# A change to a kernel

A Trainium2 kernel in Tile for eight cores. Each change is traced through the code before it is run; then its result is given, and at the end why.

## The inputs

From the reference program:

~~~python
kernel_name = 'mk_early_fusion_d1_tok_img768_r4_27a20b'
~~~

The reference program's inputs, by name, type and shape, before any split over the cores:

~~~text
x: bfloat16 [16, 3, 112, 112]
txt: bfloat16 [16, 128, 192]
L0_tok_W: bfloat16 [768, 192]
L0_tok_b: bfloat16 [192]
L0_tok_cls_token: bfloat16 [1, 1, 192]
L0_attn_w_qkv: bfloat16 [576, 192]
L0_attn_b_qkv: bfloat16 [576]
L0_attn_w_out: bfloat16 [192, 192]
L0_attn_b_out: bfloat16 [192]
L0_ffn_router_w: bfloat16 [8, 192]
L0_ffn_probe_w: bfloat16 [24, 192]
L0_ffn_router_emb: bfloat16 [8, 24]
L0_ffn_fatigue: bfloat16 [8]
L0_ffn_energy: bfloat16 [8]
L0_ffn_w_fast1: bfloat16 [8, 192, 768]
L0_ffn_w_slow1: bfloat16 [8, 192, 768]
L0_ffn_h_fast1: bfloat16 [8, 192, 768]
L0_ffn_m_gate1: bfloat16 [8]
L0_ffn_b1: bfloat16 [8, 768]
L0_ffn_w_fast2: bfloat16 [8, 768, 192]
L0_ffn_w_slow2: bfloat16 [8, 768, 192]
L0_ffn_h_fast2: bfloat16 [8, 768, 192]
L0_ffn_m_gate2: bfloat16 [8]
L0_ffn_b2: bfloat16 [8, 192]
~~~

## The kernel

This version passes the check below.

~~~python
import itertools
from concourse import bass, mybir
from concourse.libnrt import PhysicalAddress
from concourse.masks import make_identity
from concourse.replica_groups import get_dma_mask_from_physical, logical_to_physical_core_id
F32 = mybir.dt.float32
BF = mybir.dt.bfloat16
FH = mybir.dt.float16
U32 = mybir.dt.uint32
I32 = mybir.dt.int32
ET = mybir.EngineType
AF = mybir.ActivationFunctionType
ALU = mybir.AluOpType
AX = mybir.AxisListType
ALL = ("core_a", "core_b", "hbm")
GROUPS = [list(range(8))]
E_DIM = 192
NH = 12
def input_shard_spec():
    spec = {"x": (ALL, None, None, None), "txt": (ALL, None, None)}
    for n in ("w_fast1", "w_slow1", "h_fast1", "w_fast2", "w_slow2", "h_fast2"):
        spec["L0_ffn_" + n] = (ALL, None, None)
    spec["L0_ffn_m_gate1"] = (ALL,)
    spec["L0_ffn_m_gate2"] = (ALL,)
    spec["L0_ffn_b1"] = (ALL, None)
    return spec
def kernel(tc, ins, outs):
    nc = tc.nc
    out = outs[0]
    V, S, P, T, SY = nc.vector, nc.scalar, nc.gpsimd, nc.tensor, nc.sync
    g = lambda n: ins["L0_ffn_" + n]
    KP = lambda a: 96 + a
    seg = lambda ap: ap.rearrange("p (s c) -> p s c", c=206)[:, :, 0:178]
    with (
        tc.sbuf_pool(name="sb", bufs=1) as sb,
        tc.sbuf_pool(name="hp", bufs=1) as hp,
    ):
        def ld(eng, shape, src, name):
            t = sb.tile(shape, BF, name=name)
            eng.dma_start(out=t[:], in_=src)
            return t
        tile = lambda shape, dt, name: sb.tile(shape, dt, name=name)
        xs = tile([48, 157, 16], BF, "xs")
        h0t = tile([128, 2, E_DIM], BF, "h0t")
        wtok = tile([48, 16, E_DIM], BF, "wtok")
        wqkv = tile([72, 8, E_DIM], BF, "wqkv")
        wout = tile([96, 2, E_DIM + 1], BF, "wout")
        tokb = tile([1, E_DIM], BF, "tokb")
        clsv = tile([1, E_DIM], BF, "clsv")
        brow = tile([97, 576], BF, "brow")
        enf = tile([1, 16], BF, "enf")
        wf1, hf1, ws1 = [tile([97, 2, 768], BF, n) for n in ("wf1", "hf1", "ws1")]
        wf2, hf2, ws2 = [tile([128, 6, E_DIM], BF, n) for n in ("wf2", "hf2", "ws2")]
        rw = tile([8, E_DIM], BF, "rw")
        pw = tile([24, E_DIM], BF, "pw")
        emb = tile([8, 24], BF, "emb")
        b2 = tile([8, E_DIM], BF, "b2")
        mg = tile([128, 2], BF, "mg")
        mg32 = tile([128, 2], F32, "mg32")
        ident = tile([128, 128], FH, "ident")
        identb = tile([128, 128], BF, "identb")
        identp = tile([128, 128], FH, "identp")
        indp = tile([1, 128], BF, "indp")
        indc = tile([1, 128], BF, "indc")
        nhalf = tile([128, 3], F32, "nhalf")
        w1m = tile([128, 2, 768], BF, "w1m")
        w2m = tile([128, 6, E_DIM], BF, "w2m")
        w1all = tile([128, 8, 2, 768], BF, "w1all")
        w2all = tile([128, 8, 6, E_DIM], BF, "w2all")
        xT = tile([97, 2, 412], FH, "xT")
        h0T = tile([96, 2, 3, 128], FH, "h0T")
        oT = tile([97, 2, 3, 128], FH, "oT")
        qT = tile([128, 3, 412], FH, "qT")
        kT = tile([128, 3, 412], FH, "kT")
        qa = tile([128, 3, 384], FH, "qa")
        wqT = tile([97, 2, 2, NH, 32], FH, "wqT")
        wvT = tile([97, 2, E_DIM], FH, "wvT")
        woT = tile([97, 2, E_DIM], FH, "woT")
        msp = tile([128, 3, 3, 4, 32], FH, "msp")
        vT = tile([128, 2, NH, 17], FH, "vT")
        vP = tile([128, 2, NH, 17], FH, "vP")
        pT02 = tile([128, NH, 2, 178], FH, "pT02")
        pT1 = tile([128, NH, 206], FH, "pT1")
        pf02 = pT02[:].rearrange("p h i q -> p (h i q)")
        iot = tile([128, 3, 8], F32, "iot")
        iotf = tile([128, 768], FH, "iotf")
        ones = tile([128, 128], BF, "ones")
        tri = tile([128, 128], BF, "tri")
        x2b = tile([128, 3, 256], BF, "x2b")
        ysb2 = [tile([128, 2, 512], BF, f"yb{i}") for i in range(2)]
        ysort = tile([128, 2, 1080], BF, "ysort")
        evp = tile([64, 8, 2, E_DIM], BF, "evp")
        evt = tile([128, 8, 2, E_DIM], BF, "evt")
        wrN = tile([96, 2, 40], FH, "wrN")
        wz = tile([97, 2, 40], FH, "wz")
        bias = tile([128, 8], F32, "bias")
        h0q = tile([128, E_DIM], FH, "h0q")
        xw = xs[:, 1:157, :].rearrange("p (i t) x -> p i (t x)", i=2)[:, :, 0:784].rearrange("p i (h w) -> p i h w", h=7)
        def ld(eng, t, src):
            eng.dma_start(out=t, in_=src)
        def loads():
            V.memset(xs[:, 0:1, :], 0.0)
            V.memset(xs[:, 50:79, :], 0.0)
            for s in range(2):
                ld(P, h0t[64 * s : 64 * s + 64, :, :], ins["txt"].rearrange("i (p s) e -> s p i e", s=2)[s])
            ld(S, wtok[:], ins["L0_tok_W"].rearrange("(p x) e -> p x e", p=48))
            for c in range(3):
                for i in range(2):
                    ld((SY, P if c == 2 else S)[i], xw[16 * c : 16 * c + 16, i],
                       ins["x"][i, c, :, :].rearrange("(hp py) w -> py hp w", py=16))
            ld(SY, wqkv[:], ins["L0_attn_w_qkv"].rearrange("(p t) e -> p t e", t=8))
            ld(SY, brow[96:97, 0:576], ins["L0_attn_b_qkv"][:].unsqueeze(0))
            for t, n in ((wf1, "w_fast1"), (hf1, "h_fast1"), (ws1, "w_slow1")):
                ld(SY, t[0:96, :, :], g(n)[0, :, :].rearrange("(p a) f -> p a f", a=2))
            ld(SY, wf1[96:97, 1, :], g("b1")[:, :])
            for t, n in ((wf2, "w_fast2"), (hf2, "h_fast2"), (ws2, "w_slow2")):
                ld(SY, t[:], g(n)[0, :, :].rearrange("(p m) c -> p m c", m=6))
            ld(SY, wout[:, :, 0:E_DIM], ins["L0_attn_w_out"].rearrange("(p t) e -> p t e", t=2))
            ld(SY, wout[:, :, E_DIM : E_DIM + 1], ins["L0_attn_b_out"].rearrange("(p t) -> p t", t=2).unsqueeze(2))
            ld(SY, rw[:], g("router_w")[:, :])
            ld(SY, pw[:], g("probe_w")[:, :])
            ld(SY, emb[:], g("router_emb")[:, :])
            ld(SY, b2[:], g("b2")[:, :])
            ld(SY, enf[:, 0:8], g("energy")[:].unsqueeze(0))
            ld(SY, enf[:, 8:16], g("fatigue")[:].unsqueeze(0))
        def constants():
            make_identity(nc, ident[:])
            ld(P, tokb[:], ins["L0_tok_b"][:].unsqueeze(0))
            ld(P, clsv[:], ins["L0_tok_cls_token"][0, :, :])
            for i in range(2):
                ld(P, mg[:, i : i + 1], g(f"m_gate{i + 1}")[:].unsqueeze(0).to_broadcast([128, 1]))
            P.memset(nhalf[:], -0.5)
            P.memset(indp[:], 0.0)
            P.memset(indp[:, 1:50], 1.0)
            P.memset(indp[:, 79:128], 1.0)
            P.memset(indc[:], 0.0)
            P.memset(indc[:, 0:1], 1.0)
            P.memset(indc[:, 78:79], 1.0)
            P.memset(ones[:], 1.0)
            V.memset(msp[:], 0.0)
            V.tensor_copy(identb[:], ident[:])
            V.memset(wqT[:], 0.0)
            V.memset(wqT[96:97, 1, 1, :, 16:17], 1.0)
            V.memset(xT[96:97, :, :], 1.0)
            V.memset(kT[:, :, 178:206], 0.0)
            V.memset(qT[:, :, 178:206], 0.0)
        def constants2():
            P.memset(vT[:, :, :, 16:17], 1.0)
            P.memset(vP[:], 0.0)
            P.memset(vP[0:50, 0, :, 16:17], 1.0)
            P.memset(vP[64:128, 1, :, 16:17], 1.0)
            P.memset(pT1[:, :, 0:14], 1.0)
            P.memset(pT1[:, :, 192:206], 1.0)
            P.iota(iot[:], pattern=[[0, 3], [1, 8]], base=0, channel_multiplier=0, allow_small_or_imprecise_dtypes=True)
            P.iota(iotf[:], pattern=[[1, 768]], base=1, channel_multiplier=0, allow_small_or_imprecise_dtypes=True)
            P.memset(w1m[96:128, 0, :], 0.0)
            P.memset(w1m[96:128, 1, :], 0.0)
            P.memset(t1[96:97, 1, :], 0.0)
            P.affine_select(out=tri[:], in_=ones[:], compare_op=ALU.is_ge, fill=0.0, base=0, pattern=[[1, 128]], channel_multiplier=-1)
        t1 = ws1
        t2 = ws2
        fl = lambda t: t.rearrange("p m c -> p (m c)")
        def scale2():
            S.activation(fl(t2[:]), fl(ws2[:]), AF.Copy, scale=mg32[:, 1:2])
        def add1():
            V.tensor_tensor(out=fl(wf1[0:96]), in0=fl(wf1[0:96]), in1=fl(hf1[0:96]), op=ALU.add)
        def scale1():
            V.tensor_scalar(out=fl(t1[0:96]), in0=fl(ws1[0:96]), scalar1=mg32[0:96, 0:1], scalar2=None, op0=ALU.mult)
        def merge1(a):
            src = lambda t: t[0 : 96 + a, a, :].rearrange("p (k m) -> p m k", m=6)
            P.tensor_tensor(out=w1m[0 : 96 + a, a, :].rearrange("p (m k) -> p m k", m=6), in0=src(t1), in1=src(wf1), op=ALU.add)
        def add2():
            P.tensor_tensor(out=fl(wf2[:]), in0=fl(wf2[:]), in1=fl(hf2[:]), op=ALU.add)
        def spread():
            with tc.collective(replica_groups=GROUPS, shared_outs=[w1all[:], w2all[:]], sems=2) as cc:
                s1, s2 = cc.sems
                def cast(dst, src, sem):
                    return cc.remote_dma_broadcast_einops(
                        dst[:].rearrange("p r a f -> p r (a f)"), fl(src[:]), remote_sem=sem, repeat="R p f -> S p R f")
                i1 = cast(w1all, w1m, s1)
                late_memsets()
                P.tensor_tensor(out=fl(w2m[:]), in0=fl(wf2[:]), in1=fl(t2[:]), op=ALU.add)
                i2 = cast(w2all, w2m, s2)
                cc.wait_inc(s1, i1, acquire=[w1all[:]])
                cc.wait_inc(s2, i2, acquire=[w2all[:]])
        def late_memsets():
            P.tensor_copy(identp[:].rearrange("k (s p) -> k s p", s=2), ident[:].rearrange("k (p s) -> k s p", s=2))
            P.memset(x2b[:, :, 96:128], 0.0)
            P.memset(x2b[:, :, 224:256], 0.0)
            P.memset(x2b[:, :, 224:225], 1.0)
            for i in range(2):
                P.memset(ysb2[i][:, :, 0:356], 0.0)
            P.memset(ysort[:, :, 712:768], 0.0)
            P.memset(oT[96:97, :, :, :], 1.0)
        h0p = sb.tile([128, E_DIM], F32, name="h0p")
        h0 = [h0t[:, 0, :], h0p[:], h0t[:, 1, :]]
        def ln_stats(src, name):
            st = hp.tile([128, 6], F32, name=f"st{name}")
            V.bn_stats(out=st[:], in_=src)
            mv = hp.tile([128, 2], F32, name=f"mv{name}")
            V.bn_aggr(out=mv[:], in_=st[:])
            ve = hp.tile([128, 1], F32, name=f"ve{name}")
            V.tensor_scalar(out=ve[:], in0=mv[:, 1:2], scalar1=1e-5, scalar2=None, op0=ALU.add)
            rs = hp.tile([128, 1], F32, name=f"rs{name}")
            P.tensor_tensor(out=rs[:], in0=ve[:], in1=nhalf[:, 0:1], op=ALU.pow)
            return mv, rs
        def ln_norm(src, st, name):
            xn = hp.tile([128, E_DIM], FH, name=f"xn{name}")
            V.tensor_scalar(out=xn[:], in0=src, scalar1=st[0][:, 0:1], scalar2=st[1][:], op0=ALU.subtract, op1=ALU.mult)
            return xn
        with tc.psum_pool(name="psB", bufs=3) as psB:
            ring = itertools.cycle(range(3))
            sct = lambda dt=F32, shape=None: psB.tile(shape or [128, 4, 256], dt, name=f"sc{next(ring)}", bufs=1)
            po1 = psB.tile([128, 512], F32, name="po1", bufs=1)
            po02 = psB.tile([128, 2, 256], F32, name="po02", bufs=1)
            pe = po1[:, 0:E_DIM]
            def untranspose(pt, xn):
                for a in range(2):
                    T.transpose(pt[:, a, :], xn[:, 96 * a : 96 * a + 96], ident[:])
            with tc.manual_schedule(engines={ET.PE, ET.DVE, ET.Activation, ET.Pool, ET.SP}):
                loads()
                constants()
                for i in range(10):
                    T.matmul(po02[:].rearrange("p a f -> p (a f)"), lhsT=msp[:, 0, 0, :, :].rearrange("p j d -> p (j d)"),
                             rhs=msp[:].rearrange("p t g j d -> p (t g j d)")[:, 0:512], start=True, stop=True)
                sa = [ln_stats(h0[t], f"a{t}") for t in (0, 2)]
                xn0 = ln_norm(h0[0], sa[0], "a0")
                xn2 = ln_norm(h0[2], sa[1], "a2")
                for x in range(16):
                    T.matmul(pe, lhsT=xs[:, 0:128, x], rhs=wtok[:, x, :], start=(x == 0), stop=False)
                T.matmul(pe, lhsT=indp[:], rhs=tokb[:], start=False, stop=False)
                T.matmul(pe, lhsT=indc[:], rhs=clsv[:], start=False, stop=True)
                s1 = ln_stats(pe, "a1")
                S.copy(h0p[:], pe)
                S.copy(h0q[:], pe)
                add1()
                constants2()
                pval = po1[:, 256:257]
                T.matmul(pval, lhsT=indp[:], rhs=ones[0:1, 0:1], start=True, stop=False)
                T.matmul(pval, lhsT=indc[:], rhs=ones[0:1, 0:1], start=False, stop=True)
                pt0 = sct(FH, [96, 2, 128])
                untranspose(pt0, xn0)
                V.tensor_copy(xT[0:96, :, 0:128], pt0[:])
                pt2 = sct(FH, [96, 2, 128])
                untranspose(pt2, xn2)
                S.copy(xT[0:96, :, 256:384], pt2[:])
                def raw_transpose(t):
                    src, i_, dt = (h0q[:], ident, FH) if t == 1 else (h0[t], identb, BF)
                    pt = sct(dt, [96, 2, 128])
                    for c in range(2):
                        T.transpose(pt[:, c, :], src[:, c::2], i_[:])
                    S.copy(h0T[:, :, t, :], pt[:])
                raw_transpose(0)
                raw_transpose(2)
                pwq = sct(BF, [96, 2, 1024])
                for a in range(2):
                    for t in range(8):
                        T.transpose(pwq[:, a, 72 * t : 72 * t + 72], wqkv[:, t, 96 * a : 96 * a + 96], identb[0:72, 0:72])
                wsrc = lambda a, k: pwq[:, a, 0:576].rearrange("e (t p) -> e t p", p=72)[:, :, 24 * k : 24 * k + 24]
                wsrch = lambda a, k: wsrc(a, k).rearrange("e t (h y) -> e h y t", y=2)
                wdst = lambda a, k: wqT[0:96, a, k, :, 0:16].rearrange("e h (y t) -> e h y t", y=2)
                for a in range(2):
                    S.mul(wdst(a, 0), wsrch(a, 0), 0.25)
                S.mul(wqT[96:97, 1, 0, :, 0:16], brow[96:97, 0:192].rearrange("p (h d) -> p h d", h=NH), 0.25)
                xn1 = ln_norm(h0p[:], s1, "a1")
                for a in range(2):
                    V.tensor_copy(wdst(a, 1), wsrch(a, 1))
                V.tensor_copy(mg32[:], mg[:])
                V.tensor_copy(wqT[96:97, 1, 1, :, 0:16], brow[96:97, 192:384].rearrange("p (h d) -> p h d", h=NH))
                pt1 = sct(FH, [96, 2, 128])
                untranspose(pt1, xn1)
                S.copy(xT[0:96, :, 128:256], pt1[:])
                padv = hp.tile([128, 1], F32, name="padv")
                V.tensor_scalar(out=padv[:], in0=pval, scalar1=99.0, scalar2=-99.0, op0=ALU.mult, op1=ALU.add)
                V.tensor_scalar(out=iot[:, 1, :], in0=iot[:, 1, :], scalar1=padv[:], scalar2=None, op0=ALU.add)
                def project(gq):
                    for qk in (1, 0):
                        pp = sct(F32, [128, 1024])
                        for a in range(2):
                            T.matmul(pp[:, 0:356], lhsT=wqT[0 : KP(a), a, qk, 4 * gq : 4 * gq + 4, :], rhs=seg(xT[0 : KP(a), a, :]), start=(a == 0), stop=(a == 1))
                        (V.tensor_copy if gq == 2 or gq + qk == 0 else S.copy)(seg((qT, kT)[qk][:, gq, :]), pp[:, 0:356].rearrange("p (s c) -> p s c", s=2))
                def values():
                    pv = sct()
                    for t in range(3):
                        for a in range(2):
                            T.matmul(pv[:, t, 0:192], lhsT=xT[0 : KP(a), a, 128 * t : 128 * t + 128], rhs=wvT[0 : KP(a), a, :], start=(a == 0), stop=(a == 1))
                    pvv = pv[:, :, 0:192].rearrange("p t (h d) -> p t h d", h=NH)
                    S.copy(vT[:, :, :, 0:16], pvv[:, 0:3:2])
                    S.copy(vP[0:50, 0, :, 0:16], pvv[0:50, 1])
                    S.copy(vP[64:128, 1, :, 0:16], pvv[64:128, 1])
                    V.memset(vP[64:78, 1, :, :], 0.0)
                def scores(ps, kind, gq, jp, lhs, rhs, w):
                    for i in range(2):
                        for jj in range(2):
                            j = 2 * jp + jj
                            if kind == "T":
                                c0, m, off, slot = 256 * i, 128, 0, i
                            else:
                                c0, m, off, slot = 128 + 64 * i, 64, 64 * i, 0
                            T.matmul(ps[off : off + m, 2 * jj + slot, 0:178],
                                     lhsT=lhs[32 * j : 32 * j + 32, gq, c0 : c0 + m],
                                     rhs=rhs[32 * j : 32 * j + 32, gq, 206 * i : 206 * i + 178],
                                     start=True, stop=True, tile_position=(32 * j, off))
                def maxes(gq, kind, jp):
                    ps = sct()
                    scores(ps, kind, gq, jp, qT, kT, 0)
                    js = slice(2 * jp, 2 * jp + 2)
                    pv = ps[:].rearrange("p (j t) c -> p j t c", j=2)
                    if kind == "T":
                        V.tensor_reduce(out=msp[:, 0::2, gq, js, 16].rearrange("p t j -> p j t"), in_=pv[:, :, :, 0:178], axis=AX.X, op=ALU.max, negate=True)
                    else:
                        V.tensor_reduce(out=msp[:, 1, gq, js, 16], in_=pv[:, :, 0, 0:178], axis=AX.X, op=ALU.max, negate=True)
                def fold(gq):
                    pm = sct(F32, [128, 1024])
                    T.matmul(pm[:, 0:384], lhsT=ident[:], rhs=qT[:, gq, 0:384], start=True, stop=False)
                    for t in range(3):
                        T.matmul(pm[:, 128 * t : 128 * t + 128], lhsT=msp[:, t, gq, :, :].rearrange("p j d -> p (j d)"), rhs=ident[:], start=False, stop=(t == 2))
                    S.copy(qa[:, gq, :], pm[:, 0:384])
                def exps(gq, kind, jp):
                    ps = sct()
                    scores(ps, kind, gq, jp, kT, qa, 1)
                    pv = ps[:].rearrange("p (j t) c -> p j t c", j=2)
                    h = 4 * gq + 2 * jp
                    if kind == "T":
                        S.activation(pT02[:, h : h + 2, :, :], pv[:, :, :, 0:178], AF.Exp)
                    else:
                        S.activation(pT1[:, h : h + 2, 14:192], pv[:, :, 0, 0:178], AF.Exp)
                def av(gq, ts):
                    for t in ts:
                        for h in range(4 * gq, 4 * gq + 4):
                            hs = slice(17 * h, 17 * h + 17)
                            for i in (t // 2,) if t != 1 else (0, 1):
                                if t != 1:
                                    o_, w, q = po02[:, i, hs], 128, 50 * i
                                else:
                                    o_, w, q = po1[64 * i : 64 * i + 64, hs], 64, (-14 if i else 128)
                                c0 = (2 * h + i) * 178 + q
                                T.matmul(o_, lhsT=pf02[:, c0 : c0 + w], rhs=vT[:, i, h, :], start=True, stop=False)
                                T.matmul(o_, lhsT=pT1[:, h, 14 + q : 14 + q + w], rhs=vP[:, i, h, :], start=False, stop=True)
                sq = hp.tile([8, 24], F32, name="sq")
                nsq = hp.tile([8, 2], F32, name="nsq")
                rn = hp.tile([8, 1], F32, name="rn")
                ef = hp.tile([1, 8], F32, name="ef")
                efh = hp.tile([1, 8], FH, name="efh")
                def router_norm():
                    V.tensor_tensor(out=sq[:], in0=emb[:], in1=emb[:], op=ALU.mult)
                    V.tensor_reduce(out=nsq[:, 0:1], in_=sq[:], axis=AX.X, op=ALU.add)
                    V.tensor_scalar(out=nsq[:, 1:2], in0=nsq[:, 0:1], scalar1=1e-24, scalar2=None, op0=ALU.max)
                    P.tensor_tensor(out=rn[:], in0=nsq[:, 1:2], in1=nhalf[0:8, 0:1], op=ALU.pow)
                gn = hp.tile([8, 1], F32, name="gn")
                rwb = hp.tile([8, E_DIM], F32, name="rwb")
                rwc = hp.tile([8, E_DIM], FH, name="rwc")
                pwc = hp.tile([24, E_DIM], FH, name="pwc")
                embu = hp.tile([8, 24], FH, name="embu")
                ebT = hp.tile([24, 8], FH, name="ebT")
                cm = hp.tile([24, 2], F32, name="cm")
                def router_rows():
                    V.tensor_tensor(out=gn[:], in0=nsq[:, 0:1], in1=rn[:], op=ALU.mult)
                    V.tensor_reduce(out=cm[:, 0:1], in_=pw[:], axis=AX.X, op=ALU.add)
                    V.tensor_scalar(out=gn[:], in0=gn[:], scalar1=0.02 / E_DIM, scalar2=0.02 / E_DIM, op0=ALU.mult, op1=ALU.add)
                    V.tensor_scalar(out=cm[:, 0:1], in0=cm[:, 0:1], scalar1=-1.0 / E_DIM, scalar2=None, op0=ALU.mult)
                    V.tensor_scalar(out=rwb[:], in0=rw[:], scalar1=gn[:], scalar2=None, op0=ALU.add)
                    V.tensor_scalar(out=pwc[:], in0=pw[:], scalar1=cm[:, 0:1], scalar2=None, op0=ALU.add)
                    V.tensor_reduce(out=cm[0:8, 1:2], in_=rwb[:], axis=AX.X, op=ALU.add)
                    V.tensor_scalar(out=embu[:], in0=emb[:], scalar1=rn[:], scalar2=0.02, op0=ALU.mult, op1=ALU.mult)
                    V.tensor_scalar(out=cm[0:8, 1:2], in0=cm[0:8, 1:2], scalar1=-1.0 / E_DIM, scalar2=None, op0=ALU.mult)
                    V.tensor_tensor(out=ef[:], in0=enf[:, 0:8], in1=enf[:, 8:16], op=ALU.subtract)
                    V.tensor_scalar(out=rwc[:], in0=rwb[:], scalar1=cm[0:8, 1:2], scalar2=None, op0=ALU.add)
                    V.tensor_scalar(out=efh[:], in0=ef[:], scalar1=0.1, scalar2=None, op0=ALU.mult)
                def out_weights():
                    pw_ = sct(BF, [97, 2, 1024])
                    for t in range(2):
                        for a in range(2):
                            T.transpose(pw_[0 : KP(a), t, 96 * a : 96 * a + 96], wout[:, t, 96 * a : 96 * a + KP(a)], identb[0:96, 0:96])
                    for a in range(2):
                        S.copy(woT[0 : KP(a), a, :].rearrange("e (f t) -> e t f", t=2), pw_[0 : KP(a), :, 96 * a : 96 * a + 96])
                def router_cols():
                    pr_ = sct(FH, [96, 2048])
                    T.transpose(pr_[0:24, 0:8], embu[:], ident[0:8, 0:8])
                    for t in range(2):
                        T.transpose(pr_[:, 64 + 40 * t : 72 + 40 * t], rwc[:, t::2], ident[0:8, 0:8])
                        T.transpose(pr_[:, 80 + 40 * t : 104 + 40 * t], pwc[:, t::2], ident[0:24, 0:24])
                    V.tensor_copy(ebT[:], pr_[0:24, 0:8])
                    src = pr_[:, 64:144].rearrange("p (t f) -> p t f", t=2)
                    V.tensor_copy(wrN[:, :, 0:8], src[:, :, 0:8])
                    V.tensor_copy(wrN[:, :, 16:40], src[:, :, 16:40])
                def router_out():
                    pal = sct(F32, [128, 1024])
                    for t in range(2):
                        T.matmul(pal[0:96, 8 * t : 8 * t + 8], lhsT=pwc[:, t::2], rhs=ebT[:], start=True, stop=True)
                    T.matmul(pal[:, 32:40], lhsT=ones[0:1, :], rhs=efh[:], start=True, stop=True)
                    V.tensor_copy(wrN[:, :, 8:16], pal[0:96, 0:16].rearrange("p (t f) -> p t f", t=2))
                    V.tensor_copy(bias[:], pal[:, 32:40])
                    for a in range(2):
                        for t in range(2):
                            T.matmul(pal[0 : KP(a), 512 + 64 * a : 552 + 64 * a], lhsT=wout[:, t, 96 * a : 96 * a + KP(a)], rhs=wrN[:, t, :], start=(t == 0), stop=(t == 1))
                    for a in range(2):
                        V.tensor_copy(wz[0 : KP(a), a, :], pal[0 : KP(a), 512 + 64 * a : 552 + 64 * a])
                units = [("T", 0), ("T", 1), ("P", 0), ("P", 1)]
                scale1()
                project(0)
                merge1(0)
                merge1(1)
                for a in range(2):
                    S.copy(wvT[0:96, a, :].rearrange("e (p t) -> e p t", t=8), wsrc(a, 2).rearrange("e t p -> e p t"))
                S.copy(wvT[96:97, 1, :], brow[96:97, 384:576])
                for n, u in enumerate(units):
                    maxes(0, *u)
                    if n == 0:
                        project(1)
                        raw_transpose(1)
                    if n == 1:
                        scale2()
                    if n == 2:
                        out_weights()
                project(2)
                add2()
                router_norm()
                spread()
                for gq in range(2):
                    for n, u in enumerate(units):
                        maxes(gq + 1, *u)
                        if n == 0:
                            fold(gq)
                        else:
                            exps(gq, *units[n - 1])
                    exps(gq, *units[3])
                    if gq == 0:
                        values()
                router_rows()
                fold(2)
                av(0, (0,))
                exps(2, *units[0])
                exps(2, *units[1])
                av(0, (2, 1))
                exps(2, *units[2])
                router_cols()
                exps(2, *units[3])
                av(1, (0, 2))
                router_out()
                av(1, (1,))
                po = [po02[:, 0, 0:204], po1[:, 0:204], po02[:, 1, 0:204]]
                po = [p.rearrange("p (h d) -> p h d", h=NH) for p in po]
                z = [po1[:, 256 + 64 * t : 296 + 64 * t] for t in range(3)]
                acc = tile([128, 3, E_DIM], F32, "acc")
                acc16 = tile([128, E_DIM], FH, "acc16")
                ons = [hp.tile([128, NH, 16], FH, name=f"on{t}") for t in range(3)]
                mv2 = [hp.tile([128, 2], F32, name=f"mvb{t}") for t in range(3)]
                lg = hp.tile([128, 3, 8], F32, name="lg")
                mx = hp.tile([128, 3, 8], F32, name="mx")
                mi = hp.tile([128, 3, 8], U32, name="mi")
                pq = hp.tile([128, 3, 24], F32, name="pq")
                ns = hp.tile([128, 3], F32, name="ns")
                vg = hp.tile([128, 3, 2], F32, name="vg")
                rr = hp.tile([128, 3, 2], F32, name="rr")
                def s_attend(t):
                    av(2, (t,))
                rcs = [hp.tile([128, NH, 1], F32, name=f"rc{t}") for t in range(3)]
                def s_rec(t):
                    V.reciprocal(out=rcs[t][:], in_=po[t][:, :, 16:17])
                def s_norm(t):
                    V.tensor_tensor(out=ons[t][:], in0=po[t][:, :, 0:16], in1=rcs[t][:].to_broadcast([128, NH, 16]), op=ALU.mult)
                def s_turn(t):
                    pt = sct(FH, [96, 2, 128])
                    untranspose(pt, ons[t][:].rearrange("p h d -> p (h d)"))
                    S.copy(oT[0:96, :, t, :], pt[:])
                def s_proj(t):
                    pj = sct(F32, [128, 1024])[:, 0:E_DIM]
                    for a in range(2):
                        T.matmul(pj, lhsT=oT[0 : KP(a), a, t, :], rhs=woT[0 : KP(a), a, :], start=(a == 0), stop=(a == 1))
                    for c in range(2):
                        T.matmul(z[t], lhsT=h0T[:, c, t, :], rhs=wrN[:, c, :], start=(c == 0), stop=False)
                    for a in range(2):
                        T.matmul(z[t], lhsT=oT[0 : KP(a), a, t, :], rhs=wz[0 : KP(a), a, :], start=False, stop=(a == 1))
                    V.tensor_tensor(out=acc[:, t, :], in0=pj, in1=h0[t], op=ALU.add)
                    S.activation(pq[:, t, :], z[t][:, 16:40], AF.Square, accum_out=ns[:, t : t + 1])
                def s_stat(t):
                    st = hp.tile([128, 6], F32, name=f"stb{t}")
                    V.bn_stats(out=st[:], in_=acc[:, t, :])
                    return st
                sts = {}
                def s_stat1(t):
                    sts[t] = s_stat(t)
                def s_stat2(t):
                    V.bn_aggr(out=mv2[t][:], in_=sts[t][:])
                def s_guard1(t):
                    V.tensor_scalar(out=vg[:, t, 0:1], in0=mv2[t][:, 1:2], scalar1=1e-5, scalar2=None, op0=ALU.add)
                def s_guard2(t):
                    V.scalar_tensor_tensor(out=vg[:, t, 1:2], in0=vg[:, t, 0:1], scalar=1e-24, in1=ns[:, t : t + 1], op0=ALU.mult, op1=ALU.max)
                def s_log1(t):
                    V.scalar_tensor_tensor(out=lg[:, t, :], in0=z[t][:, 0:8], scalar=rr[:, t, 0:1], in1=bias[:], op0=ALU.mult, op1=ALU.add)
                def s_log2(t):
                    V.scalar_tensor_tensor(out=lg[:, t, :], in0=z[t][:, 8:16], scalar=rr[:, t, 1:2], in1=lg[:, t, :], op0=ALU.mult, op1=ALU.add)
                def s_max(t):
                    V.max(out=mx[:, t, :], in_=lg[:, t, :])
                def s_idx(t):
                    V.max_index(out=mi[:, t, :], in_max=mx[:, t, :], in_values=lg[:, t, :])
                def normed(t):
                    V.tensor_scalar(out=x2b[:, t, :].rearrange("p (a c) -> p a c", a=2)[:, :, 0:96], in0=acc[:, t, :].rearrange("p (c a) -> p a c", a=2),
                                    scalar1=mv2[t][:, 0:1], scalar2=rr[:, t, 0:1], op0=ALU.subtract, op1=ALU.mult)
                order = (0, 2, 1)
                for step in (s_attend, s_rec, s_norm, s_turn, s_proj, s_stat1, s_stat2, s_guard1, s_guard2):
                    for t in order:
                        step(t)
                P.tensor_tensor(out=rr[:], in0=vg[:], in1=nhalf[:].unsqueeze(2).to_broadcast([128, 3, 2]), op=ALU.pow)
                for step in (s_log1, s_log2, s_max, s_idx):
                    for t in order:
                        step(t)
                P.tensor_copy(acc16[:], acc[:, 1, :])
                P.memset(evp[0:1, 0, 0, 0:2], 0.0)
                P.memset(evt[0:1, 0, 0, 0:2], 0.0)
                mm = hp.tile([128, 3, 2, 2, 8], BF, name="mm")
                iob = iot[:].unsqueeze(2).to_broadcast([128, 3, 2, 8])
                mib = mi[:, :, 0:2].unsqueeze(3).to_broadcast([128, 3, 2, 8])
                V.tensor_tensor(out=mm[:, :, :, 0, :], in0=iob, in1=mib, op=ALU.is_equal)
                V.tensor_tensor(out=mm[:, :, :, 1, :], in0=iob, in1=mib, op=ALU.is_gt)
                for t in order:
                    normed(t)
                pcnt = po02[:].rearrange("p a f -> p (a f)")
                ptot = pcnt[:, 0:16].rearrange("p (k e) -> p k e", k=2)
                prk = pcnt[:, 256:280].rearrange("p (k e) -> p k e", k=3)
                for t in range(3):
                    for j in range(2):
                        T.matmul(ptot, lhsT=ones[:], rhs=mm[:, t, j, :, :], start=(t + j == 0), stop=(t + j == 3))
                for t in range(3):
                    seq = [(tri, t, j) for j in range(2)] + [(ones, u, j) for u in range(t) for j in range(2)]
                    for n, (w, u, j) in enumerate(seq):
                        T.matmul(prk[:, t, :], lhsT=w[:], rhs=mm[:, u, j, 0, :], start=(n == 0), stop=(n == len(seq) - 1))
                cnt = hp.tile([1, 16], I32, name="cnt")
                msum = hp.tile([128, 3, 8], F32, name="msum")
                V.tensor_tensor(out=msum[:], in0=mm[:, :, 0, 0, :], in1=mm[:, :, 1, 0, :], op=ALU.add)
                V.tensor_scalar(out=cnt[:, 0:8], in0=ptot[0:1, 0, :], scalar1=1.0, scalar2=None, op0=ALU.max)
                V.tensor_copy(cnt[:, 8:16], ptot[0:1, 1, :])
                rk = sb.tile([128, 3, 8], F32, name="rk")
                V.tensor_tensor(out=rk[:], in0=prk, in1=msum[:], op=ALU.mult)
                offs = sb.tile([128, 1, 8], F32, name="offs")
                V.tensor_copy(offs[:], ptot[:, 1:2, :])
        why = "counts are clamped to 1..356 and offsets to 0..712 by construction"
        NMAX = 356
        gs = [sb.tile([128, 3, NMAX], BF, name=f"gs{i}") for i in range(3)]
        xg = [sb.tile([128, 2, 512], BF, name=f"xg{i}") for i in range(3)]
        hr = [sb.tile([128, 2, 512], BF, name=f"hr{i}") for i in range(3)]
        hx = [sb.tile([128, 6, 512], BF, name=f"hx{i}") for i in range(2)]
        gp = sb.tile([128, 3, 2, 768], FH, name="gp")
        gpa = sb.tile([128, 3, 768], FH, name="gpa")
        gpT = sb.tile([128, 6, 384], FH, name="gpT")
        with tc.psum_pool(name="psD", bufs=4) as psD:
            sh = lambda ap, eng, e: ap.shape_from_register(eng.shape_register(e))
            def onehot(e):
                for t in range(3):
                    V.tensor_scalar(out=gs[e % 3][:, t, :], in0=iotf[:, 0:NMAX], scalar1=rk[:, t, e : e + 1], scalar2=None, op0=ALU.is_equal)
            def warm(ps, n):
                for i in range(n):
                    T.matmul(ps, lhsT=ident[:], rhs=iotf[:, 0:512], start=True, stop=True)
            def gather(e):
                px = psD.tile([128, 2, 512], F32, name="pp")
                warm(px[:, 0, :], 1)
                for a in range(2):
                    for t in range(3):
                        T.matmul(sh(px[:, a, 0:NMAX], T, e), lhsT=x2b[:, t, 128 * a : 128 * a + 128], rhs=sh(gs[e % 3][:, t, :], T, e), start=(t == 0), stop=(t == 2))
                S.activation(sh(xg[e % 3][:, :, 0:NMAX], S, e), sh(px[:, :, 0:NMAX], S, e), AF.Copy)
            def fc1(e, mps):
                for mp in mps:
                    ph = psD.tile([128, 2, 512], F32, name="pp")
                    for mi_ in range(2):
                        m = 2 * mp + mi_
                        for a in range(2):
                            T.matmul(sh(ph[:, mi_, 0:NMAX], T, e), lhsT=w1all[:, e, a, 128 * m : 128 * m + 128], rhs=sh(xg[e % 3][:, a, 0:NMAX], T, e), start=(a == 0), stop=(a == 1))
                    r = hr[mp]
                    if e < 5 and mp > 0:
                        S.activation(sh(r[:, :, 0:NMAX], S, e), sh(ph[:, :, 0:NMAX], S, e), AF.Relu)
                    else:
                        V.tensor_scalar(out=sh(r[:, :, 0:NMAX], V, e), in0=sh(ph[:, :, 0:NMAX], V, e), scalar1=0.0, scalar2=None, op0=ALU.max)
                    S.activation(sh(hx[e % 2][:, 2 * mp : 2 * mp + 2, 0:NMAX], S, e), sh(r[:, :, 0:NMAX], S, e), AF.Square)
            def fc2(e):
                py = psD.tile([128, 2, 512], F32, name="pp")
                for a in range(2):
                    for m in range(6):
                        T.matmul(sh(py[:, a, 0:NMAX], T, e), lhsT=w2all[:, e, m, 64 * a : 64 * a + 128], rhs=sh(hx[e % 2][:, m, 0:NMAX], T, e), start=(m == 0), stop=(m == 5))
                if e < 4:
                    S.activation(sh(ysb2[e % 2][:, :, 0:NMAX], S, e), sh(py[:, :, 0:NMAX], S, e), AF.Copy)
                else:
                    V.tensor_scalar(out=sh(ysb2[e % 2][:, :, 0:NMAX], V, e), in0=sh(py[:, :, 0:NMAX], V, e), scalar1=1.0, scalar2=None, op0=ALU.mult)
                (V if e == 7 else P).tensor_copy(ysort[:, :, bass.ds(orr[e], NMAX)], ysb2[e % 2][:, :, 0:NMAX])
            turn = [ident[:], identp[:], ident[:]]
            def scat(k):
                pt = psD.tile([128, 2, 512], F32, name="pp")
                for t in range(3):
                    T.matmul(pt[:, 0, 128 * t : 128 * t + 128], lhsT=gpa[:, t, 128 * k : 128 * k + 128], rhs=turn[t], start=True, stop=True)
                S.copy(gpT[:, k, :], pt[:, 0, 0:384])
            def load_counts(et, eng, dims):
                _, nr = nc.values_load_multi_w_load_instructions(cnt[0:1, 0:8], engines=[et], min_val=1, max_val=NMAX, skip_runtime_bounds_check_because=why)
                for e in range(0, 8, 4):
                    eng.move_shape([eng.shape_register(e + i) for i in range(4)], [[(1, nr[e + i])] + dims for i in range(4)])
            sink = sb.tile([128, 1], F32, name="sink")
            slot = sb.tile([128, 3, 2], F32, name="slot")
            g12 = sb.tile([128, 3, 2, 1], F32, name="g12")
            gT = sb.tile([8, 3, 128], BF, name="gT")
            def slots():
                rko = hp.tile([128, 3, 1, 8], F32, name="rko")
                V.tensor_tensor(out=rko[:, :, 0, :], in0=rk[:], in1=offs[:].to_broadcast([128, 3, 8]), op=ALU.add)
                rks = hp.tile([128, 3, 2, 8], F32, name="rks")
                V.tensor_tensor(out=rks[:], in0=mm[:, :, :, 0, :], in1=rko[:].to_broadcast([128, 3, 2, 8]), op=ALU.mult)
                d = hp.tile([128, 3, 1], F32, name="d")
                V.tensor_tensor(out=d[:], in0=mx[:, :, 1:2], in1=mx[:, :, 0:1], op=ALU.subtract)
                V.tensor_reduce(out=slot[:], in_=rks[:], axis=AX.X, op=ALU.add)
                ex = hp.tile([128, 3, 1], F32, name="ex")
                S.activation(ex[:], d[:], AF.Exp)
                return ex
            def gating(ex):
                d = hp.tile([128, 3, 1], F32, name="d1")
                V.tensor_scalar(out=d[:], in0=ex[:], scalar1=1.0, scalar2=None, op0=ALU.add)
                V.reciprocal(out=g12[:, :, 0, :], in_=d[:])
                V.tensor_tensor(out=g12[:, :, 1, :], in0=g12[:, :, 0, :], in1=ex[:], op=ALU.mult)
            def bias_gates():
                gm = hp.tile([128, 3, 2, 8], F32, name="gm")
                V.tensor_tensor(out=gm[:], in0=mm[:, :, :, 0, :], in1=g12[:].to_broadcast([128, 3, 2, 8]), op=ALU.mult)
                gb = hp.tile([128, 3, 8], BF, name="gb")
                V.tensor_tensor(out=gb[:], in0=gm[:, :, 0, :], in1=gm[:, :, 1, :], op=ALU.add)
                return gb
            def bias_transpose(gb):
                pg = psD.tile([8, 3, 128], F32, name="pp")
                for t in range(3):
                    T.matmul(pg[:, t, :], lhsT=gb[:, t, :], rhs=turn[t], start=True, stop=True)
                S.copy(gT[:], pg[:])
            def weights(t):
                for j in range(2):
                    V.tensor_scalar(out=gp[:, t, j, :], in0=iotf[:], scalar1=slot[:, t, j : j + 1], scalar2=g12[:, t, j, :], op0=ALU.is_equal, op1=ALU.mult)
                P.tensor_tensor(out=gpa[:, t, :], in0=gp[:, t, 0, :], in1=gp[:, t, 1, :], op=ALU.add)
            with tc.manual_schedule(engines={ET.PE, ET.DVE, ET.Activation}):
                load_counts(ET.PE, T, [])
                load_counts(ET.Activation, S, [(512, 2)])
                onehot(0)
                gather(0)
                onehot(1)
                load_counts(ET.DVE, V, [(512, 2)])
                _, orr = nc.values_load_multi_w_load_instructions(cnt[0:1, 8:16], engines=[ET.Pool, ET.DVE], min_val=0, max_val=712, skip_runtime_bounds_check_because=why)
                gather(1)
                onehot(2)
                for e in range(8):
                    fc1(e, (0, 1, 2))
                    if e < 6:
                        gather(e + 2)
                    if e > 0:
                        fc2(e - 1)
                    if e < 5:
                        onehot(e + 3)
                    if e == 0:
                        ex = slots()
                    if e == 1:
                        gating(ex)
                    if 1 < e < 5:
                        weights(e - 2)
                    if e == 4:
                        gb = bias_gates()
                    if e == 5:
                        bias_transpose(gb)
                    if e > 4:
                        scat(2 * (e - 5))
                        scat(2 * (e - 5) + 1)
                fc2(7)
                pw_ = psD.tile([128, 2, 512], F32, name="pp")
                warm(pw_[:, 0, :], 4)
                V.tensor_copy(sink[:], pw_[:, 0, 0:1])
            yk = sb.tile([128, 6, E_DIM], BF, name="yk")
            pa = [psD.tile([128, 2, 512], F32, name="pp") for i in range(2)]
            po = [pa[0][:, 0, 0:192], pa[0][:, 1, 0:192], pa[1][:, 0, 0:192]]
            with tc.manual_schedule(engines={ET.PE, ET.DVE, ET.Activation}):
                def untr(k2):
                    pt = psD.tile([128, 2, 1024], BF, name="pp")
                    for j in range(2):
                        ks = slice(128 * (2 * k2 + j), 128 * (2 * k2 + j) + 128)
                        T.transpose(pt[:, 0, 192 * j : 192 * j + 128], ysort[:, 0, ks], identb[:])
                        T.transpose(pt[:, 0, 192 * j + 64 : 192 * j + 192], ysort[:, 1, ks], identb[:])
                    (V.tensor_copy if k2 == 1 else S.copy)(yk[:, 2 * k2 : 2 * k2 + 2, :], pt[:, 0, 0:384])
                for k2 in range(3):
                    untr(k2)
                ysb = [sb.tile([128, E_DIM], BF, name=f"ysb{t}") for t in range(3)]
                for t in (1, 2, 0):
                    T.matmul(po[t], lhsT=gT[:, t, :], rhs=b2[:], start=True, stop=False)
                    if t == 1:
                        T.matmul(po[t], lhsT=identp[:], rhs=acc16[:], start=False, stop=False)
                    for k in range(6):
                        T.matmul(po[t], lhsT=gpT[:, k, 128 * t : 128 * t + 128], rhs=yk[:, k, :], start=False, stop=(k == 5))
                    if t == 1:
                        V.tensor_copy(ysb[t][:], po[t])
                    else:
                        V.tensor_tensor(out=ysb[t][:], in0=po[t], in1=acc[:, t, :], op=ALU.add)
        with tc.collective(replica_groups=GROUPS, shared_outs=[evp[:], evt[:]], sems=3) as cc:
            of = out.rearrange("(r i) n c -> i r (n c)", i=2)
            for arm in tc.SwitchCoreId([ET.Pool, ET.SP, ET.Activation], n=128):
                rank = arm.logical % 8
                phys = [logical_to_physical_core_id(arm.logical - rank + r) for r in range(8)]
                dst = PhysicalAddress.from_phys(phys[0])
                to = dict(pid=dst.pnc, routing_id=dst.rid, dma_engine_mask=get_dma_mask_from_physical(phys[rank], phys[0]))
                for i in range(2):
                    for s in range(2):
                        cc.remote_dma(evp[32 * i : 32 * i + 25, rank, s, :], ysb[1][64 * s + 39 * i : 64 * s + 39 * i + 25, :], remote_sem=cc.sems[0], **to)
                for i in (1, 0):
                    for s in range(2):
                        cc.remote_dma(evt[64 * i : 64 * i + 64, rank, s, :], ysb[2 * i][64 * s : 64 * s + 64, :], remote_sem=cc.sems[1 + i], **to)
                if rank == 0:
                    total = sum(get_dma_mask_from_physical(phys[r], phys[0]).bit_count() for r in range(8))
                    cc.wait_inc(cc.sems[0], 4 * total, acquire=[evp[:]])
                    for i, eng in ((0, SY), (1, S)):
                        eng.dma_start(out=of[i, :, 0 : 50 * E_DIM].rearrange("r (p f) -> p r f", f=2 * E_DIM), in_=evp[32 * i : 32 * i + 25, :, :, :].rearrange("p r s c -> p r (s c)"))
                    for i, eng in ((1, SY), (0, S)):
                        cc.wait_inc(cc.sems[1 + i], 2 * total, acquire=[evt[64 * i : 64 * i + 64]])
                        eng.dma_start(out=of[i, :, 50 * E_DIM : 178 * E_DIM].rearrange("r (p f) -> p r f", f=2 * E_DIM),
                                      in_=evt[64 * i : 64 * i + 64, :, :, :].rearrange("p r s c -> p r (s c)"))
~~~

## The check

Each version is built for the chip and then run in the instruction-level simulator with its race detector on. The run must end, and the outputs must be finite and agree with the reference within bounds. A version can fail by a data race, a semaphore race, a deadlock, NaN or inf, wrong values, a read of memory that it has not written, or a refusal by the build. The simulator fills memory that was never written with NaN and refuses most reads of bytes that still belong to an earlier tile. Tile gives a tile its slot at its first write; tiles of one tag take their slots in the order in which the code first writes them, while other ready work may be reordered; a deadlock over slots is found when the kernel is built. The race detector takes semaphore waits and drains, with what follows from them, as order. Queue order serves between TensorE's matmuls and transposes, except in the row-tile case below; on another engine it does not order a compute instruction's write after an earlier compute instruction's read, whatever the distance. It also counts as data races, when nothing orders them, two engines on one PSUM bank and 32-partition quadrant, reads included; two matmuls from different row tiles of one tiling mode into one bank and quadrant; and two Pool instructions in which different Q7 cores both read or both write the same 16 partitions, the cores being counted from each operand's start partition. A wait on an engine's compute instruction covers its earlier compute instructions. Most reads of SBUF or PSUM bytes last written under another tensor's name are refused, padding included.

## Change 1, to the kernel above

~~~diff
--- before.py
+++ after.py
@@ -211,21 +211,23 @@
         with tc.psum_pool(name="psB", bufs=3) as psB:
             ring = itertools.cycle(range(3))
             sct = lambda dt=F32, shape=None: psB.tile(shape or [128, 4, 256], dt, name=f"sc{next(ring)}", bufs=1)
-            po1 = psB.tile([128, 512], F32, name="po1", bufs=1)
-            po02 = psB.tile([128, 2, 256], F32, name="po02", bufs=1)
-            pe = po1[:, 0:E_DIM]
+            ring2 = itertools.cycle(range(2))
+            smt = lambda dt, shape: psB.tile(shape, dt, name=f"so{next(ring2)}", bufs=1)
             def untranspose(pt, xn):
                 for a in range(2):
                     T.transpose(pt[:, a, :], xn[:, 96 * a : 96 * a + 96], ident[:])
             with tc.manual_schedule(engines={ET.PE, ET.DVE, ET.Activation, ET.Pool, ET.SP}):
                 loads()
                 constants()
+                idle = smt(F32, [128, 512])
                 for i in range(10):
-                    T.matmul(po02[:].rearrange("p a f -> p (a f)"), lhsT=msp[:, 0, 0, :, :].rearrange("p j d -> p (j d)"),
+                    T.matmul(idle[:], lhsT=msp[:, 0, 0, :, :].rearrange("p j d -> p (j d)"),
                              rhs=msp[:].rearrange("p t g j d -> p (t g j d)")[:, 0:512], start=True, stop=True)
                 sa = [ln_stats(h0[t], f"a{t}") for t in (0, 2)]
                 xn0 = ln_norm(h0[0], sa[0], "a0")
                 xn2 = ln_norm(h0[2], sa[1], "a2")
+                pe_ = smt(F32, [128, 512])
+                pe = pe_[:, 0:E_DIM]
                 for x in range(16):
                     T.matmul(pe, lhsT=xs[:, 0:128, x], rhs=wtok[:, x, :], start=(x == 0), stop=False)
                 T.matmul(pe, lhsT=indp[:], rhs=tokb[:], start=False, stop=False)
@@ -235,18 +237,18 @@
                 S.copy(h0q[:], pe)
                 add1()
                 constants2()
-                pval = po1[:, 256:257]
+                pval = sct()[:, 0, 0:1]
                 T.matmul(pval, lhsT=indp[:], rhs=ones[0:1, 0:1], start=True, stop=False)
                 T.matmul(pval, lhsT=indc[:], rhs=ones[0:1, 0:1], start=False, stop=True)
-                pt0 = sct(FH, [96, 2, 128])
+                pt0 = smt(FH, [96, 2, 128])
                 untranspose(pt0, xn0)
                 V.tensor_copy(xT[0:96, :, 0:128], pt0[:])
-                pt2 = sct(FH, [96, 2, 128])
+                pt2 = smt(FH, [96, 2, 128])
                 untranspose(pt2, xn2)
                 S.copy(xT[0:96, :, 256:384], pt2[:])
                 def raw_transpose(t):
                     src, i_, dt = (h0q[:], ident, FH) if t == 1 else (h0[t], identb, BF)
-                    pt = sct(dt, [96, 2, 128])
+                    pt = smt(dt, [96, 2, 128])
                     for c in range(2):
                         T.transpose(pt[:, c, :], src[:, c::2], i_[:])
                     S.copy(h0T[:, :, t, :], pt[:])
@@ -267,7 +269,7 @@
                     V.tensor_copy(wdst(a, 1), wsrch(a, 1))
                 V.tensor_copy(mg32[:], mg[:])
                 V.tensor_copy(wqT[96:97, 1, 1, :, 0:16], brow[96:97, 192:384].rearrange("p (h d) -> p h d", h=NH))
-                pt1 = sct(FH, [96, 2, 128])
+                pt1 = smt(FH, [96, 2, 128])
                 untranspose(pt1, xn1)
                 S.copy(xT[0:96, :, 128:256], pt1[:])
                 padv = hp.tile([128, 1], F32, name="padv")
@@ -275,7 +277,7 @@
                 V.tensor_scalar(out=iot[:, 1, :], in0=iot[:, 1, :], scalar1=padv[:], scalar2=None, op0=ALU.add)
                 def project(gq):
                     for qk in (1, 0):
-                        pp = sct(F32, [128, 1024])
+                        pp = smt(F32, [128, 512])
                         for a in range(2):
                             T.matmul(pp[:, 0:356], lhsT=wqT[0 : KP(a), a, qk, 4 * gq : 4 * gq + 4, :], rhs=seg(xT[0 : KP(a), a, :]), start=(a == 0), stop=(a == 1))
                         (V.tensor_copy if gq == 2 or gq + qk == 0 else S.copy)(seg((qT, kT)[qk][:, gq, :]), pp[:, 0:356].rearrange("p (s c) -> p s c", s=2))
@@ -311,7 +313,7 @@
                     else:
                         V.tensor_reduce(out=msp[:, 1, gq, js, 16], in_=pv[:, :, 0, 0:178], axis=AX.X, op=ALU.max, negate=True)
                 def fold(gq):
-                    pm = sct(F32, [128, 1024])
+                    pm = smt(F32, [128, 512]) if gq < 2 else sct(F32, [128, 1024])
                     T.matmul(pm[:, 0:384], lhsT=ident[:], rhs=qT[:, gq, 0:384], start=True, stop=False)
                     for t in range(3):
                         T.matmul(pm[:, 128 * t : 128 * t + 128], lhsT=msp[:, t, gq, :, :].rearrange("p j d -> p (j d)"), rhs=ident[:], start=False, stop=(t == 2))
@@ -368,7 +370,7 @@
                     V.tensor_scalar(out=rwc[:], in0=rwb[:], scalar1=cm[0:8, 1:2], scalar2=None, op0=ALU.add)
                     V.tensor_scalar(out=efh[:], in0=ef[:], scalar1=0.1, scalar2=None, op0=ALU.mult)
                 def out_weights():
-                    pw_ = sct(BF, [97, 2, 1024])
+                    pw_ = smt(BF, [97, 2, 192])
                     for t in range(2):
                         for a in range(2):
                             T.transpose(pw_[0 : KP(a), t, 96 * a : 96 * a + 96], wout[:, t, 96 * a : 96 * a + KP(a)], identb[0:96, 0:96])
@@ -429,6 +431,8 @@
                         values()
                 router_rows()
                 fold(2)
+                po1 = psB.tile([128, 512], F32, name="so0", bufs=1)
+                po02 = psB.tile([128, 2, 256], F32, name="so1", bufs=1)
                 av(0, (0,))
                 exps(2, *units[0])
                 exps(2, *units[1])
~~~

### Trace

1. Hunks in order.
 - Pool head: `po1`, `po02`, `pe` go. `ring2` and `smt` make tags `so0` and `so1`, each with `bufs=1`.
 - Warm-up matmuls write a new `idle` ([128,512] F32). `pe_` is a new `smt` tile.
 - `pval` moves from `po1[:, 256:257]` to `sct()[:, 0, 0:1]`.
 - `pt0`, `pt2`, `raw_transpose`, `pt1` move from `sct` to `smt`.
 - `project` takes `smt(F32, [128, 512])`.
 - `fold` takes `smt` for gq < 2, otherwise `sct`.
 - `out_weights` takes `smt(BF, [97, 2, 192])`.
 - `po1` and `po02` are created after `fold(2)` under the names `so0` and `so1`.

2. PSUM space. The three `sc` tags hold [128,4,256] F32 = 4096 B, two banks each, so 6 banks. The largest `so` tiles are [128,512] F32 and [128,2,256] F32, both 2048 B, so one bank each. The total is 8 banks, which is all that the Trainium skill's PSUM page gives a partition, and equal to the old 6 + 1 + 1. Each tag's first tile is already at its full size (`idle`, `pe_`, `pval`'s `sct()`, `pwq` at 2·1024·2 = 4096 B, then a `maxes` tile), so no slot has to grow. It fits.

3. Run `ring2` by hand: idle so0, pe_ so1, pt0 so0, pt2 so1, raw(0) so0, raw(2) so1, pt1 so0, project(0) k so1 and q so0, project(1) k so1 and q so0, raw(1) so1, out_weights so0, project(2) k so1 and q so0, fold(0) so1, fold(1) so0. `fold(2)` uses `sct`, and then come po1 (so0) and po02 (so1). Seventeen `smt` calls occur before the two fixed names.

4. Does any tile still have a reader after its successor's first write, which could stall the in-order PE for ever? On so0: `idle` has no reader; pt0 is read by `V.tensor_copy(xT[0:96, :, 0:128], pt0[:])` before raw(0); raw(0) and pt1 are read by `S.copy` directly after their transposes; each `pp` is copied inside its own loop trip; `pw_` is copied inside `out_weights`; fold(1) is read by `S.copy(qa[:, gq, :], pm[:, 0:384])`. Every reader precedes the next so0 tile.

5. On so1: `pe` is read by `s1 = ln_stats(pe, "a1")`, `S.copy(h0p[:], pe)` and `S.copy(h0q[:], pe)`, all written before pt2. The late `ln_norm(h0p[:], s1, "a1")` reads `h0p`, not `pe`. The others are read directly: pt2, raw(2), k of project(0), k of project(1), raw(1), k of project(2), fold(0). Then po02 is first written in `av(0, (0,))`, after fold(0)'s copy. Nothing is held across.

6. Could cross-engine order still close a cycle? raw(0) now waits for VectorE's copy of pt0. In front of that copy VectorE has the `a1` statistics and `add1()`, which wait for `pe`, Pool and the wf1/hf1 loads. The `pe` matmuls precede raw(0) on PE, and the loads come from SP. Pool's `pow` needs VectorE's earlier `ve`. No edge returns to raw(0), so the cost is waiting only.

7. `pval` is the one long-lived ring tile. The `sct` ring now goes pval sc0, pwq sc1, maxes(0) units sc2, sc0, sc1, sc2. Unit 1 reuses sc0, and `V.tensor_scalar(out=padv[:], in0=pval` is written before `project` is even called. Unit 2 reuses sc1, and the last read of `pwq` is the `S.copy(wvT[0:96, a, :]...wsrc(a, 2)` pair, just before the units loop. Both are released in time.

8. The middle of the ring: maxes(1,u0) sc0, maxes u1 sc1, exps u0 sc2, maxes u2 sc0, exps u1 sc1, maxes u3 sc2, exps u2 sc0, exps u3 sc1, values sc2. Each has its reader at the end of its own function. The tail (fold(2), exps, `pr_`, `pal`, `s_turn`, `s_proj`) is likewise self-contained.

9. Bank conflicts. Within `scores`, jj = 0 fills slots 0–1 (bank 0) and jj = 1 slots 2–3 (bank 1), so different row tiles remain in different banks. Does reuse bring an unordered row-tile pair? Slot reuse waits for the old tile's VectorE or ScalarE reader, which waited for the old matmuls. The sole reuse without a reader is idle to pt0: msp has 128 partitions and xn0 has 128, so both use the full array rows and PE queue order suffices. The Trainium skill states that matmuls complete in program order.

10. `pw_` shrinks so that both t halves share a bank. Offsets are t·384 + a·192 bytes, all multiples of 4, with runs of 96 elements, an even count. The PSUM page's rule for 2-byte transposes is therefore met, and each element lands at its own address. Clearing the bank's written-bits harms nothing, because no accumulation group is open in that tile. Inputs all have 96 rows starting at partition 0. The copies read `pw_[0 : KP(a), :, 96 * a : 96 * a + 96]`, exactly the written ranges: columns 0–95 on 96 partitions and 96–191 on 97.

11. Accumulation in `fold`: `pm[:, 0:384]` opens with start=True over all 384 columns, then three start=False slices add. All of it is within one 2 KiB bank, at 1536 B. `project` uses 356 of 512 columns in one bank. Neither crosses a bank.

12. Reads of stale names. Do the late `po1` and `po02` expose bytes of fold(0) or fold(1)? Reads of po cover columns 0:204 (12 heads × 17), written by `av` for h = 0..11; for t = 1 both 64-partition halves are written. `z` sits at 256 + 64t, 40 wide, ending at 424, and is written by `s_proj` with start on its first matmul. `pcnt[:, 0:16]` and `[:, 256:280]` are written before they are read. `pval` reads one column that its two matmuls write on all 128 partitions. The other transposed tiles are read only in their written ranges, after their transposes. No stale byte is met.

13. Python names. `av` refers to `po1` and `po02` as enclosing names, assigned just before its first call. `po`, `z` and `pcnt` come later still. No use of the old `po02` remains in the warm-up, and `pe` is assigned before its matmuls. No name is missing.

14. Removed sharing: `pe` and `pval` no longer live in the later `po1`. No ordering rested on that, because the readers of each are tracked by tile. SBUF, the collectives and the semaphores are untouched.

15. Weighing: no fault was found. The riskiest new access is the write of pt2 over `pe` in so1, with readers on two engines; the line that closes it is `S.copy(h0q[:], pe)`, with the `a1` statistics before it. Next is po1/po02 taking over the fold slots, closed by the `S.copy(qa[...])` in `fold`. The forecast is a pass.

Verdict before the run: it passes the check (chance of passing: 90 in 100).

### Result

The version passed the check.

## Why change 1 passed

A near version deadlocked:

~~~text
concourse.bass_interp.DeadlockException: Deadlock detected!
Tile so1_295 (needed by I-296, InstMatmult from kernel.py::218) is waiting for a slot of tag 'so1' (without tag= or offset=, a tile's tag is its name) of pool 'psB' (bufs=1); all of that tag's slots are held by so1_247.
If the tiles on a line above must be live at the same time, raise bufs= for their tag or give some of them another tag.
Core 0, ins I-297, InstMatmult from kernel.py::218 deadlocked waiting for instruction I-296, InstMatmult from kernel.py::218 to start in instruction I-297
[cut]
~~~

From that version to this one:

~~~diff
--- before.py
+++ after.py
@@ -238,5 +238,5 @@
                 add1()
                 constants2()
-                pval = pe_[:, 256:257]
+                pval = sct()[:, 0, 0:1]
                 T.matmul(pval, lhsT=indp[:], rhs=ones[0:1, 0:1], start=True, stop=False)
                 T.matmul(pval, lhsT=indc[:], rhs=ones[0:1, 0:1], start=False, stop=True)
~~~

The easiest place to break is the second `so1` tile. `pe_` takes `so1` with `bufs=1`, and the next tile of that tag is `pt2`, whose transposes stand early on the TensorE queue. `pe_` must therefore lose its last reader without needing anything behind those transposes. Here its readers are `ln_stats(pe, "a1")`, `S.copy(h0p[:], pe)` and `S.copy(h0q[:], pe)`, all issued before `pt2`. `pval = sct()[:, 0, 0:1]` puts the late-read column on `sc0`, which is next taken by the second `maxes(0, ...)` unit, after the `padv` read.

The near version kept `pval = pe_[:, 256:257]`. Its message says `so1_295`, needed by an `InstMatmult`, waits for the slot held by `so1_247`: likely `pt2` behind `pe_`. The last reader was then the `V.tensor_scalar` that writes `padv`. On VectorE it follows `V.tensor_copy(wdst(a, 1), wsrch(a, 1))`, which needs the `pwq` transposes, which stand behind `pt2` on TensorE. That closes the cycle.

The message gives the rule: tiles that must be live together need more `bufs=` or another tag. The full cycle is read from the code, since the message is cut.

On a chip. No chip run of this version is shown, and a pass in the simulator leaves that open.

The trace in hindsight. Steps 5 and 7 decided it: the first shows every `pe_` reader ahead of `pt2`, the second places `pval` on `sc0` and its read before that slot's reuse. Step 7 is false in "the one long-lived ring tile": `pwq` on `sc1` lives longer, since its last read, the `S.copy` into `wvT`, follows both the `padv` read and `project(0)`. The same step then handles `pwq` correctly. The recounts hold: 17 `smt` calls before the fixed names, 8 banks, and offsets of 384 and 192 bytes in `pw_`. The pass settles the slot doubt at the build and the stale-byte doubt for the simulator.

To carry over. When PSUM scratch moves to rotating tags with `bufs=1`, find the last reader of every slice of each tile and check that nothing it waits for stands behind the next tile of that tag on an in-order engine. A small column parked in another tile's bank extends that tile's life.
